# A change to a kernel

A Trainium2 kernel in Tile. Each change is traced through the code before it is run; then its result is given, and at the end why.

## The inputs

From the reference program:

~~~python
kernel_name = 'mk_cond_resid_d1_seqx_r2_c37050'
_drawn_inputs = setup_inputs
def setup_inputs(seed: int=0):
    np.random.seed(seed)
    _w = jnp.asarray
    def _rec_inputs():
        import jax
        import jax.numpy as jnp
        _rk = jax.random.key(seed)
        x = 7.22e-05 + 1 * jax.random.normal(jax.random.fold_in(_rk, 1), (8, 512, 1024), jnp.float32)
        _lenS = 512 - jax.random.randint(jax.random.fold_in(_rk, 7), (8,), 0, max(1, 512 // 4) + 1, jnp.int32)
        _lenS2 = 512 - jax.random.randint(jax.random.fold_in(_rk, 8), (8,), 0, max(1, 512 // 4) + 1, jnp.int32)
        cond_2048 = jax.random.bernoulli(jax.random.fold_in(_rk, 11), 0.5063, (8, 1024)).astype(jnp.float32)
        return (x, cond_2048)
    x, cond_2048 = _rec_inputs()
    def _L0_cond_setup():
        import jax, jax.numpy as jnp
        import numpy as np
        NH = 8
        NEG = -1e+30
        key = jax.random.key(seed)
        k1, k2, k3, k4 = jax.random.split(key, 4)
        B, D, T = (4, 512, 1024)
        x = jax.random.normal(k1, (B, D, T), dtype=jnp.float32)
        mask = jax.random.randint(k2, (B, T), 0, 2).astype(jnp.float32)
        lim = float(np.sqrt(6.0 / (D + D)))
        Wq = jax.random.uniform(k3, (D, D), dtype=jnp.float32, minval=-lim, maxval=lim)
        Wo = jax.random.uniform(k4, (D, D), dtype=jnp.float32, minval=-lim, maxval=lim)
        return {'x': x, 'mask': mask, 'Wq': Wq, 'Wo': Wo}
    _L0_cond_all = _L0_cond_setup()
    _L0_cond_in = {k: v for k, v in _L0_cond_all.items() if k in ('Wq', 'Wo')}
    del _L0_cond_all
    return {'x': x, 'cond_2048': cond_2048, 'L0_cond_Wq': _L0_cond_in['Wq'], 'L0_cond_Wo': _L0_cond_in['Wo']}
def setup_inputs(seed=0):
    import zlib
    import numpy as np
    out = dict(_drawn_inputs(seed))
    spreads = {}
    factors = {}
    for name, (base, spread) in spreads.items():
        noise = np.random.default_rng([zlib.crc32(name.encode()), seed]).standard_normal(out[name].shape)
        drawn = base * np.exp(spread * noise) if base else spread * noise
        out[name] = jnp.asarray(drawn.astype(out[name].dtype))
    for name, factor in factors.items():
        out[name] = (out[name] * factor).astype(out[name].dtype)
    return out
~~~

## The kernel

This version passes the check below.

~~~python
import math
from collections import deque
from contextlib import ExitStack
import concourse.bass as bass
import concourse.tile as tile
from concourse import mybir
from concourse.masks import make_identity
from concourse._compat import with_exitstack
F32 = mybir.dt.float32
AF = mybir.ActivationFunctionType
ALU = mybir.AluOpType
PSUM = bass.MemoryType.PSUM
DRAM = bass.MemoryType.DRAM
NH = 8
NEG = -1e30
BIG = 3.0e38
Q = 32
@with_exitstack
def kernel_body(
    ctx: ExitStack,
    tc: tile.TileContext,
    x: bass.AP,
    mask: bass.AP,
    wq: bass.AP,
    wo: bass.AP,
    out: bass.AP,
):
    nc = tc.nc
    B, D, T = x.shape
    P = 128
    DK = D // NH
    SCALE = 1.0 / math.sqrt(DK)
    ND = D // P
    NT = T // P
    NB = 512
    NN = T // NB
    G = NB // P
    A = P // Q
    const = ctx.enter_context(tc.tile_pool(name="const", bufs=1))
    sb = ctx.enter_context(tc.tile_pool(name="sb", bufs=2))
    ps = ctx.enter_context(tc.tile_pool(name="ps", bufs=2, space=PSUM))
    dr = ctx.enter_context(tc.tile_pool(name="dr", bufs=2, space=DRAM))
    ident = const.tile([P, P], F32, name="ident")
    make_identity(nc, ident)
    wqT = const.tile([P, ND, D], F32, name="wqT")
    woT = const.tile([P, ND, D], F32, name="woT")
    def bank(name):
        return ps.tile([P, NB], F32, tag="t", name=name, bufs=4)
    xs, cqs, ncs, npens = {}, {}, {}, {}
    def load_batch(b):
        xs[b] = []
        for c in range(ND):
            xt = sb.tile([P, T], F32, tag="x", name=f"x_{b}_{c}", bufs=ND)
            nc.sync.dma_start(xt, x[b, c * P : (c + 1) * P, :])
            xs[b].append(xt)
    def load_mask(b):
        cq = sb.tile([P, NT], F32, tag="cq", name=f"cq_{b}")
        with nc.allow_non_contiguous_dma(reason="a column of the mask"):
            nc.sync.dma_start(cq, mask[b].rearrange("(t p) -> p t", p=P))
        n = sb.tile([P, NB], F32, tag="nc", name=f"nc_{b}")
        for r in range(2):
            nc.sync.dma_start(
                n[r * DK : (r + 1) * DK, :],
                mask[b, r * NB : (r + 1) * NB].partition_broadcast(DK),
            )
        nc.gpsimd.tensor_scalar(n, n, -SCALE, None, ALU.mult)
        npen = sb.tile([P, T], F32, tag="npen", name=f"npen_{b}")
        nc.sync.dma_start(npen, mask[b].partition_broadcast(P))
        nc.gpsimd.tensor_scalar(npen, npen, -1.0, NEG, ALU.add, ALU.mult)
        cqs[b], ncs[b], npens[b] = cq, n, npen
    def load_weights(w, nm):
        wn = sb.tile([P, ND, D], F32, tag="r", name=f"{nm}_n")
        nc.sync.dma_start(wn, w.rearrange("(c p) d -> p c d", p=P))
        return wn
    def turn_weights(wn, wT, nm):
        for dc in range(ND):
            pt = bank(f"{nm}_t{dc}")
            for ec in range(ND):
                nc.tensor.transpose(
                    pt[:, ec * P : (ec + 1) * P], wn[:, ec, dc * P : (dc + 1) * P], ident
                )
            if dc % 2:
                nc.scalar.copy(wT[:, dc, :], pt)
            else:
                nc.vector.tensor_copy(wT[:, dc, :], pt)
    q2s, k2s, v4s = {}, {}, {}
    def prep_tasks(b, pr):
        nm = f"{b}_{pr}"
        qT = sb.tile([P, T], F32, tag="qT", name=f"qT_{nm}", bufs=1)
        def project(n):
            cols = slice(n * NB, (n + 1) * NB)
            pq = bank(f"pq_{nm}_{n}")
            for dc in range(ND):
                nc.tensor.matmul(
                    pq,
                    wqT[:, dc, pr * P : (pr + 1) * P],
                    xs[b][dc][:, cols],
                    start=(dc == 0),
                    stop=(dc == ND - 1),
                )
            nc.scalar.copy(qT[:, cols], pq)
            if n < NN - 1:
                return
            for h in range(2):
                rows = slice(h * DK, (h + 1) * DK)
                q2 = sb.tile([P, T], F32, tag="q2", name=f"q2_{nm}_{h}", bufs=3)
                nc.sync.dma_start(q2[0:DK, :], qT[rows, :])
                nc.sync.dma_start(q2[DK:P, 0:NB], qT[rows, NB:T])
                nc.sync.dma_start(q2[DK:P, NB:T], qT[rows, 0:NB])
                k2 = sb.tile([P, NB], F32, tag="k2", name=f"k2_{nm}_{h}", bufs=3)
                nc.gpsimd.tensor_tensor(k2, q2[:, 0:NB], ncs[b], ALU.mult)
                q2s[b, pr, h], k2s[b, pr, h] = q2, k2
        def values():
            v = sb.tile([P, T], F32, tag="v", name=f"v_{nm}", bufs=1)
            nc.vector.transpose(
                v.rearrange("p (j b) -> p b j", j=Q), qT.rearrange("p (b j) -> p b j", j=Q)
            )
            vds[b, pr] = dr.tile([P, T], F32, tag="vd", name=f"vd_{nm}", bufs=3)
            nc.sync.dma_start(vds[b, pr], v)
        return [lambda n=n: project(n) for n in range(NN)] + [values]
    vds = {}
    def spread(b, pr, h):
        if (b, pr) not in vds:
            return
        v4 = sb.tile([P, DK, T // Q], F32, tag="v4", name=f"v4_{b}_{pr}_{h}", bufs=2)
        for a in range(A):
            nc.sync.dma_start(
                v4[a * Q : (a + 1) * Q, :, :].rearrange("i (d j) b -> i d (j b)", d=2),
                vds[b, pr][h * DK : (h + 1) * DK, :].rearrange("(d i) n -> i d n", i=Q),
            )
        v4s[b, pr, h] = v4
    es, rs, sums, ris, tes, rbs, cTs, avs = {}, {}, {}, {}, {}, {}, {}, {}
    def scores(u):
        b, pr, h, c = u
        nm = "%d_%d_%d_%d" % u
        q2, k2 = q2s[b, pr, h], k2s[b, pr, h]
        s = ps.tile([P, T], F32, tag="s", name=f"s_{nm}")
        for r in range(2):
            at = (c * P + r * NB) % T
            nc.tensor.matmul(
                s[:, r * NB : (r + 1) * NB],
                q2[r * DK : (r + 1) * DK, at : at + P],
                k2[r * DK : (r + 1) * DK, :],
                start=True,
                stop=True,
            )
        if c == 0:
            sums[b, pr, h] = sb.tile([P, NT], F32, tag="sum", name=f"sum_{nm}")
            rs[b, pr, h] = sb.tile([P, T // Q, NT, Q], F32, tag="r", name=f"r_{nm}")
        e = sb.tile([P, T], F32, tag="e", name=f"e_{nm}", bufs=4)
        least = sb.tile([P, 1], F32, tag="least", name=f"least_{nm}", bufs=4)
        nc.vector.tensor_tensor_reduce(
            e, s, npens[b], cqs[b][:, c : c + 1], BIG, ALU.add, ALU.min, least
        )
        nc.scalar.activation(
            e, e, AF.Exp, bias=least, scale=-1.0, accum_out=sums[b, pr, h][:, c : c + 1]
        )
        es[u] = e
    def turn(u):
        b, pr, h, c = u
        nc.vector.transpose(
            rs[b, pr, h][:, :, c, :], es.pop(u).rearrange("p (b j) -> p b j", j=Q)
        )
    def invert(head):
        ris[head] = sb.tile([P, NT], F32, tag="ri", name="ri_%d_%d_%d" % head)
        nc.vector.reciprocal(ris[head], sums.pop(head))
    def shares(head):
        b, pr, h = head
        nm = "%d_%d_%d" % head
        ri = ris.pop(head)
        pt = bank(f"pr_{nm}")
        nc.tensor.transpose(pt[:NT, :P], ri, ident)
        rt = sb.tile([NT, P], F32, tag="rt", name=f"rt_{nm}")
        nc.scalar.copy(rt, pt[:NT, :P])
        row = dr.tile([NT, P], F32, tag="row", name=f"row_{nm}")
        nc.sync.dma_start(row, rt)
        if h == 0:
            rbs[b, pr] = sb.tile([P, T], F32, tag="rb", name=f"rb_{nm}", bufs=1)
        nc.sync.dma_start(
            rbs[b, pr][h * DK : (h + 1) * DK, :],
            row.rearrange("t p -> (t p)").partition_broadcast(DK),
        )
    def attend(head, part):
        b, pr, h = head
        nm = "%d_%d_%d" % head
        v4, r = v4s[head], rs[head]
        if part == 0:
            avs[head] = [bank(f"av_{nm}_{a}") for a in range(A)]
        av = avs[head]
        for g in range(part * A // 2, (part + 1) * A // 2):
            for t in range(NT):
                m = t % 2
                for a in range(A):
                    nc.tensor.matmul(
                        av[a][m * DK : (m + 1) * DK, 0 : NT * Q],
                        v4[a * Q : (a + 1) * Q, :, A * t + g],
                        r[a * Q : (a + 1) * Q, A * t + g, :, :].rearrange("p c j -> p (c j)"),
                        start=(g == 0 and t < 2),
                        stop=(g == A - 1 and t >= NT - 2),
                    )
        if part == 0:
            return
        rows = slice(h * DK, (h + 1) * DK)
        if h == 0:
            tes[b, pr] = [
                sb.tile([P, NT, A, Q], F32, tag=f"te{m}", name=f"te{m}_{nm}", bufs=1)
                for m in range(2)
            ]
            cTs[b, pr] = [
                sb.tile([P, NB], F32, tag="cT", name=f"cT_{nm}_{n}", bufs=10) for n in range(NN)
            ]
        te = tes[b, pr]
        for a in range(A):
            for m in range(2):
                nc.scalar.copy(
                    te[m][rows, :, a, :],
                    av[a][m * DK : (m + 1) * DK, 0 : NT * Q].rearrange("p (c j) -> p c j", j=Q),
                )
        del avs[head], rs[head]
        flat = [te[m].rearrange("p c a j -> p (c a j)") for m in range(2)]
        for n in range(NN):
            cols = slice(n * NB, (n + 1) * NB)
            nc.gpsimd.tensor_tensor(
                flat[0][rows, cols], flat[0][rows, cols], flat[1][rows, cols], ALU.add
            )
            nc.gpsimd.tensor_tensor(
                cTs[b, pr][n][rows, :], flat[0][rows, cols], rbs[b, pr][rows, cols], ALU.mult
            )
        if h == 1 and pr == ND - 1:
            outs.extend(lambda ec=ec, n=n: output(b, ec, n) for n in range(NN) for ec in range(ND))
    def output(b, ec, n):
        nm = f"{b}_{ec}_{n}"
        cols = slice(n * NB, (n + 1) * NB)
        xr = sb.tile([P, NB], F32, tag="xr", name=f"xr_{nm}")
        nc.sync.dma_start(xr, x[b, ec * P : (ec + 1) * P, cols])
        po = bank(f"po_{nm}")
        for dc in range(ND):
            nc.tensor.matmul(
                po,
                woT[:, dc, ec * P : (ec + 1) * P],
                cTs[b, dc][n],
                start=(dc == 0),
                stop=(dc == ND - 1),
            )
        o = sb.tile([P, NB], F32, tag="o", name=f"o_{nm}")
        nc.scalar.copy(o, po)
        nc.gpsimd.tensor_tensor(o, o, xr, ALU.add)
        nc.gpsimd.dma_start(out[b, ec * P : (ec + 1) * P, cols], o)
    order = [(b, pr) for b in range(B) for pr in range(ND)]
    heads = [(b, pr, h) for b, pr in order for h in range(2)]
    preps, outs = deque(), deque()
    with tc.manual_schedule():
        wqn = load_weights(wq, "wq")
        load_batch(0)
        load_mask(0)
        won = load_weights(wo, "wo")
        turn_weights(wqn, wqT, "wq")
        for task in prep_tasks(*order[0]):
            task()
        for h in range(2):
            spread(*order[0], h)
        turn_weights(won, woT, "wo")
        last = None
        for i in range(len(heads) + 1):
            head = heads[i] if i < len(heads) else None
            before = heads[i - 1] if i else None
            if head:
                b, pr, h = head
                if h == 0:
                    nxt = order.index((b, pr)) + 1
                    if nxt < len(order):
                        preps.extend(prep_tasks(*order[nxt]))
                elif pr == ND - 2 and b + 1 < B:
                    load_batch(b + 1)
                    load_mask(b + 1)
            for s in range(NT // 2):
                for c in (2 * s, 2 * s + 1):
                    if head:
                        scores((*head, c))
                    if last:
                        turn(last)
                        if last[3] == NT - 1:
                            invert(last[:3])
                    last = (*head, c) if head else None
                if s in (1, 2) and before:
                    attend(before, s - 1)
                    if s == 2 and order.index(before[:2]) + 1 < len(order):
                        spread(*order[order.index(before[:2]) + 1], before[2])
                if s in (0, 3):
                    if preps:
                        preps.popleft()()
                    if outs and not (head and head[2] == 0):
                        outs.popleft()()
                if s == 0 and before:
                    shares(before)
        while outs:
            outs.popleft()()
_INS = ['x', 'cond_2048', 'L0_cond_Wq', 'L0_cond_Wo']
_OUTS = [((8, 512, 1024), 'float32')]
def kernel(**inputs):
    import numpy as _np
    import concourse.bacc as _bacc
    import concourse.tile as _tile
    from concourse import mybir as _mybir
    from concourse.bass_utils import run_bass_kernel_spmd as _run
    nc = _bacc.Bacc("TRN2", target_bir_lowering=False, num_devices=1)
    arrays, args = {}, []
    for name in _INS:
        a = _np.ascontiguousarray(inputs[name])
        arrays[f"in_{name}_dram"] = a
        args.append(nc.dram_tensor(f"in_{name}_dram", a.shape, _mybir.dt.from_np(a.dtype), kind="ExternalInput").ap())
    for i, (shape, dtype) in enumerate(_OUTS):
        dt = _mybir.dt.from_np(_np.dtype(dtype))
        args.append(nc.dram_tensor(f"out_{i}_dram", shape, dt, kind="ExternalOutput").ap())
    with _tile.TileContext(nc) as tc:
        kernel_body(tc, *args)
    r = _run(nc, [arrays], core_ids=[0])
    got = tuple(r.results[0][f"out_{i}_dram"] for i in range(len(_OUTS)))
    return got[0]
~~~

## The check

Each version is built for the chip and then run in the instruction-level simulator with its race detector on. The run must end, and the outputs must be finite and agree with the reference within bounds. A version can fail by a data race, a semaphore race, a deadlock, NaN or inf, wrong values, a read of memory that it has not written, or a refusal by the build. The simulator fills memory that was never written with NaN and refuses most reads of bytes that still belong to an earlier tile. Tile gives a tile its slot at its first write; tiles of one tag take their slots in the order in which the code first writes them, while other ready work may be reordered; a deadlock over slots is found when the kernel is built. The race detector takes semaphore waits and drains, with what follows from them, as order. Queue order serves between TensorE's matmuls and transposes, except in the row-tile case below; on another engine it does not order a compute instruction's write after an earlier compute instruction's read, whatever the distance. It also counts as data races, when nothing orders them, two engines on one PSUM bank and 32-partition quadrant, reads included; two matmuls from different row tiles of one tiling mode into one bank and quadrant; and two Pool instructions in which different Q7 cores both read or both write the same 16 partitions, the cores being counted from each operand's start partition. A wait on an engine's compute instruction covers its earlier compute instructions. Most reads of SBUF or PSUM bytes last written under another tensor's name are refused, padding included.

## Change 1, to the kernel above

~~~diff
--- before.py
+++ after.py
@@ -34,6 +34,8 @@
     NT = T // P
     NB = 512
     NN = T // NB
+    NF = D // DK
+    W = NB // 2
     G = NB // P
     A = P // Q
     const = ctx.enter_context(tc.tile_pool(name="const", bufs=1))
@@ -42,32 +44,41 @@
     dr = ctx.enter_context(tc.tile_pool(name="dr", bufs=2, space=DRAM))
     ident = const.tile([P, P], F32, name="ident")
     make_identity(nc, ident)
-    wqT = const.tile([P, ND, D], F32, name="wqT")
-    woT = const.tile([P, ND, D], F32, name="woT")
+    wqT = const.tile([P, NF, D], F32, name="wqT")
+    woT = const.tile([P, NF, D], F32, name="woT")
+    ris = [const.tile([P, Q], F32, name=f"ri_{i}") for i in range(2)]
+    for ri in ris:
+        nc.gpsimd.memset(ri, 1.0)
     def bank(name):
         return ps.tile([P, NB], F32, tag="t", name=name, bufs=4)
     xs, cqs, ncs, npens = {}, {}, {}, {}
     def load_batch(b):
         xs[b] = []
-        for c in range(ND):
-            xt = sb.tile([P, T], F32, tag="x", name=f"x_{b}_{c}", bufs=ND)
-            nc.sync.dma_start(xt, x[b, c * P : (c + 1) * P, :])
+        for c in range(NF):
+            xt = sb.tile([P, NB], F32, tag="x", name=f"x_{b}_{c}", bufs=NF)
+            for r in range(NN):
+                nc.sync.dma_start(
+                    xt[r * DK : (r + 1) * DK, :],
+                    x[b, c * DK : (c + 1) * DK, r * NB : (r + 1) * NB],
+                )
             xs[b].append(xt)
     def load_mask(b):
         cq = sb.tile([P, NT], F32, tag="cq", name=f"cq_{b}")
         with nc.allow_non_contiguous_dma(reason="a column of the mask"):
             nc.sync.dma_start(cq, mask[b].rearrange("(t p) -> p t", p=P))
-        n = sb.tile([P, NB], F32, tag="nc", name=f"nc_{b}")
+        npen = sb.tile([P, T], F32, tag="npen", name=f"npen_{b}")
+        nc.sync.dma_start(npen, mask[b].partition_broadcast(P))
+        nc.gpsimd.tensor_scalar(npen, npen, -1.0, NEG, ALU.add, ALU.mult)
+        cqs[b], npens[b] = cq, npen
+    def load_key_mask(b):
+        n = sb.tile([P, NB], F32, tag="nc", name=f"nc_{b}", bufs=1)
         for r in range(2):
             nc.sync.dma_start(
                 n[r * DK : (r + 1) * DK, :],
                 mask[b, r * NB : (r + 1) * NB].partition_broadcast(DK),
             )
         nc.gpsimd.tensor_scalar(n, n, -SCALE, None, ALU.mult)
-        npen = sb.tile([P, T], F32, tag="npen", name=f"npen_{b}")
-        nc.sync.dma_start(npen, mask[b].partition_broadcast(P))
-        nc.gpsimd.tensor_scalar(npen, npen, -1.0, NEG, ALU.add, ALU.mult)
-        cqs[b], ncs[b], npens[b] = cq, n, npen
+        ncs[b] = n
     def load_weights(w, nm):
         wn = sb.tile([P, ND, D], F32, tag="r", name=f"{nm}_n")
         nc.sync.dma_start(wn, w.rearrange("(c p) d -> p c d", p=P))
@@ -79,37 +90,47 @@
                 nc.tensor.transpose(
                     pt[:, ec * P : (ec + 1) * P], wn[:, ec, dc * P : (dc + 1) * P], ident
                 )
-            if dc % 2:
-                nc.scalar.copy(wT[:, dc, :], pt)
-            else:
-                nc.vector.tensor_copy(wT[:, dc, :], pt)
-    q2s, k2s, v4s = {}, {}, {}
+            for h in range(2):
+                for r in range(2):
+                    dst = wT[r * DK : (r + 1) * DK, 2 * dc + h, :]
+                    src = pt[h * DK : (h + 1) * DK, :]
+                    if r:
+                        nc.scalar.copy(dst, src)
+                    else:
+                        nc.vector.tensor_copy(dst, src)
+    qds, q2s, k2s, v4s = {}, {}, {}, {}
+    def load_head(b, pr, h):
+        if pr == 0 and h == 0:
+            load_key_mask(b)
+        q2 = sb.tile([P, T], F32, tag="q2", name=f"q2_{b}_{pr}_{h}")
+        k2 = sb.tile([P, NB], F32, tag="k2", name=f"k2_{b}_{pr}_{h}")
+        qd = qds[b, pr][h * DK : (h + 1) * DK, :]
+        nc.sync.dma_start(q2[0:DK, :], qd)
+        nc.sync.dma_start(q2[DK:P, 0:NB], qd[:, NB:T])
+        nc.sync.dma_start(q2[DK:P, NB:T], qd[:, 0:NB])
+        nc.gpsimd.tensor_tensor(k2, q2[:, 0:NB], ncs[b], ALU.mult)
+        q2s[b, pr, h], k2s[b, pr, h] = q2, k2
     def prep_tasks(b, pr):
         nm = f"{b}_{pr}"
         qT = sb.tile([P, T], F32, tag="qT", name=f"qT_{nm}", bufs=1)
-        def project(n):
-            cols = slice(n * NB, (n + 1) * NB)
-            pq = bank(f"pq_{nm}_{n}")
-            for dc in range(ND):
-                nc.tensor.matmul(
-                    pq,
-                    wqT[:, dc, pr * P : (pr + 1) * P],
-                    xs[b][dc][:, cols],
-                    start=(dc == 0),
-                    stop=(dc == ND - 1),
-                )
-            nc.scalar.copy(qT[:, cols], pq)
-            if n < NN - 1:
-                return
-            for h in range(2):
-                rows = slice(h * DK, (h + 1) * DK)
-                q2 = sb.tile([P, T], F32, tag="q2", name=f"q2_{nm}_{h}", bufs=3)
-                nc.sync.dma_start(q2[0:DK, :], qT[rows, :])
-                nc.sync.dma_start(q2[DK:P, 0:NB], qT[rows, NB:T])
-                nc.sync.dma_start(q2[DK:P, NB:T], qT[rows, 0:NB])
-                k2 = sb.tile([P, NB], F32, tag="k2", name=f"k2_{nm}_{h}", bufs=3)
-                nc.gpsimd.tensor_tensor(k2, q2[:, 0:NB], ncs[b], ALU.mult)
-                q2s[b, pr, h], k2s[b, pr, h] = q2, k2
+        def project(i):
+            cols = slice(i * W, (i + 1) * W)
+            pq = [bank(f"pq_{nm}_{i}_{r}") for r in range(NN)]
+            for c in range(NF):
+                for r in range(NN):
+                    rows = slice(r * DK, (r + 1) * DK)
+                    nc.tensor.matmul(
+                        pq[r][:, :W],
+                        wqT[rows, c, pr * P : (pr + 1) * P],
+                        xs[b][c][rows, cols],
+                        start=(c == 0),
+                        stop=(c == NF - 1),
+                    )
+            for r in range(NN):
+                nc.scalar.copy(qT[:, r * NB + i * W : r * NB + (i + 1) * W], pq[r][:, :W])
+            if i == 1:
+                qds[b, pr] = dr.tile([P, T], F32, tag="qd", name=f"qd_{nm}", bufs=3)
+                nc.sync.dma_start(qds[b, pr], qT)
         def values():
             v = sb.tile([P, T], F32, tag="v", name=f"v_{nm}", bufs=1)
             nc.vector.transpose(
@@ -117,7 +138,7 @@
             )
             vds[b, pr] = dr.tile([P, T], F32, tag="vd", name=f"vd_{nm}", bufs=3)
             nc.sync.dma_start(vds[b, pr], v)
-        return [lambda n=n: project(n) for n in range(NN)] + [values]
+        return [lambda i=i: project(i) for i in range(2)] + [values]
     vds = {}
     def spread(b, pr, h):
         if (b, pr) not in vds:
@@ -129,7 +150,7 @@
                 vds[b, pr][h * DK : (h + 1) * DK, :].rearrange("(d i) n -> i d n", i=Q),
             )
         v4s[b, pr, h] = v4
-    es, rs, sums, ris, tes, rbs, cTs, avs = {}, {}, {}, {}, {}, {}, {}, {}
+    es, rs, sums, rbs, cTs, avs = {}, {}, {}, {}, {}, {}
     def scores(u):
         b, pr, h, c = u
         nm = "%d_%d_%d_%d" % u
@@ -147,7 +168,7 @@
         if c == 0:
             sums[b, pr, h] = sb.tile([P, NT], F32, tag="sum", name=f"sum_{nm}")
             rs[b, pr, h] = sb.tile([P, T // Q, NT, Q], F32, tag="r", name=f"r_{nm}")
-        e = sb.tile([P, T], F32, tag="e", name=f"e_{nm}", bufs=4)
+        e = sb.tile([P, T], F32, tag="e", name=f"e_{nm}", bufs=3)
         least = sb.tile([P, 1], F32, tag="least", name=f"least_{nm}", bufs=4)
         nc.vector.tensor_tensor_reduce(
             e, s, npens[b], cqs[b][:, c : c + 1], BIG, ALU.add, ALU.min, least
@@ -158,28 +179,33 @@
         es[u] = e
     def turn(u):
         b, pr, h, c = u
+        r = rs[b, pr, h].rearrange("p (n m) c j -> p n m c j", m=2)[:, :, :, c, :]
+        other = Q * ((c + NT // 2) % NT - c)
+        pattern = [list(d) for d in r.ap]
+        pattern[2][0] += other
         nc.vector.transpose(
-            rs[b, pr, h][:, :, c, :], es.pop(u).rearrange("p (b j) -> p b j", j=Q)
+            bass.AP(r.tensor, r.offset, pattern),
+            es.pop(u).rearrange("p (n m j) -> p n m j", m=2, j=Q),
         )
     def invert(head):
-        ris[head] = sb.tile([P, NT], F32, tag="ri", name="ri_%d_%d_%d" % head)
-        nc.vector.reciprocal(ris[head], sums.pop(head))
-    def shares(head):
         b, pr, h = head
         nm = "%d_%d_%d" % head
-        ri = ris.pop(head)
-        pt = bank(f"pr_{nm}")
-        nc.tensor.transpose(pt[:NT, :P], ri, ident)
-        rt = sb.tile([NT, P], F32, tag="rt", name=f"rt_{nm}")
-        nc.scalar.copy(rt, pt[:NT, :P])
+        ri = ris[h]
+        nc.vector.reciprocal(ri[:, :NT], sums.pop(head))
+        rt = sb.tile([P, Q], F32, tag="rt", name=f"rt_{nm}")
+        nc.vector.transpose(rt, ri)
         row = dr.tile([NT, P], F32, tag="row", name=f"row_{nm}")
-        nc.sync.dma_start(row, rt)
-        if h == 0:
-            rbs[b, pr] = sb.tile([P, T], F32, tag="rb", name=f"rb_{nm}", bufs=1)
-        nc.sync.dma_start(
-            rbs[b, pr][h * DK : (h + 1) * DK, :],
-            row.rearrange("t p -> (t p)").partition_broadcast(DK),
-        )
+        for a in range(A):
+            nc.sync.dma_start(row[:, a * Q : (a + 1) * Q], rt[a * Q : a * Q + NT, :])
+        rb = sb.tile([P, NB], F32, tag="rb", name=f"rb_{nm}", bufs=1)
+        for r in range(NN):
+            nc.sync.dma_start(
+                rb[r * DK : (r + 1) * DK, :],
+                row[r * NT // 2 : (r + 1) * NT // 2, :]
+                .rearrange("t p -> (t p)")
+                .partition_broadcast(DK),
+            )
+        rbs[head] = rb
     def attend(head, part):
         b, pr, h = head
         nm = "%d_%d_%d" % head
@@ -187,65 +213,62 @@
         if part == 0:
             avs[head] = [bank(f"av_{nm}_{a}") for a in range(A)]
         av = avs[head]
-        for g in range(part * A // 2, (part + 1) * A // 2):
-            for t in range(NT):
-                m = t % 2
+        for t in range(NT):
+            for m in range(2):
+                k = A * t + 2 * part + m
                 for a in range(A):
                     nc.tensor.matmul(
                         av[a][m * DK : (m + 1) * DK, 0 : NT * Q],
-                        v4[a * Q : (a + 1) * Q, :, A * t + g],
-                        r[a * Q : (a + 1) * Q, A * t + g, :, :].rearrange("p c j -> p (c j)"),
-                        start=(g == 0 and t < 2),
-                        stop=(g == A - 1 and t >= NT - 2),
+                        v4[a * Q : (a + 1) * Q, :, k],
+                        r[a * Q : (a + 1) * Q, k, :, :].rearrange("p c j -> p (c j)"),
+                        start=(part == 0 and t == 0),
+                        stop=(part == 1 and t == NT - 1),
                     )
         if part == 0:
             return
-        rows = slice(h * DK, (h + 1) * DK)
-        if h == 0:
-            tes[b, pr] = [
-                sb.tile([P, NT, A, Q], F32, tag=f"te{m}", name=f"te{m}_{nm}", bufs=1)
-                for m in range(2)
-            ]
-            cTs[b, pr] = [
-                sb.tile([P, NB], F32, tag="cT", name=f"cT_{nm}_{n}", bufs=10) for n in range(NN)
-            ]
-        te = tes[b, pr]
+        te = sb.tile([P, NT, A, Q], F32, tag="te", name=f"te_{nm}", bufs=1)
         for a in range(A):
-            for m in range(2):
-                nc.scalar.copy(
-                    te[m][rows, :, a, :],
-                    av[a][m * DK : (m + 1) * DK, 0 : NT * Q].rearrange("p (c j) -> p c j", j=Q),
+            nc.scalar.copy(
+                te[:, :, a, :], av[a][:, 0 : NT * Q].rearrange("p (c j) -> p c j", j=Q)
+            )
+        del avs[head], rs[head]
+        te = te.rearrange("p c a j -> p (c a j)")
+        tx = sb.tile([P, NB], F32, tag="tx", name=f"tx_{nm}", bufs=1)
+        nc.sync.dma_start(tx[0:DK, :], te[DK:P, NB:T])
+        nc.sync.dma_start(tx[DK:P, :], te[0:DK, NB:T])
+        nc.gpsimd.tensor_tensor(tx, tx, te[:, 0:NB], ALU.add)
+        cTs[head] = []
+        for i in range(2):
+            cols = slice(i * W, (i + 1) * W)
+            cT = sb.tile([P, W], F32, tag="cT", name=f"cT_{nm}_{i}", bufs=20)
+            nc.gpsimd.tensor_tensor(cT, tx[:, cols], rbs[head][:, cols], ALU.mult)
+            cTs[head].append(cT)
+        del rbs[head]
+        if h == 1 and pr == ND - 1:
+            outs.extend(lambda ec=ec, i=i: output(b, ec, i) for i in range(2) for ec in range(ND))
+    def output(b, ec, i):
+        nm = f"{b}_{ec}_{i}"
+        x3 = x[b, ec * P : (ec + 1) * P, :].rearrange("p (r t) -> p r t", r=NN)
+        o3 = out[b, ec * P : (ec + 1) * P, :].rearrange("p (r t) -> p r t", r=NN)
+        cols = slice(i * W, (i + 1) * W)
+        xr = sb.tile([P, NN, W], F32, tag="xr", name=f"xr_{nm}")
+        nc.sync.dma_start(xr, x3[:, :, cols])
+        po = [bank(f"po_{nm}_{r}") for r in range(NN)]
+        for f in range(NF):
+            for r in range(NN):
+                rows = slice(r * DK, (r + 1) * DK)
+                nc.tensor.matmul(
+                    po[r][:, :W],
+                    woT[rows, f, ec * P : (ec + 1) * P],
+                    cTs[b, f // 2, f % 2][i][rows, :],
+                    start=(f == 0),
+                    stop=(f == NF - 1),
                 )
-        del avs[head], rs[head]
-        flat = [te[m].rearrange("p c a j -> p (c a j)") for m in range(2)]
-        for n in range(NN):
-            cols = slice(n * NB, (n + 1) * NB)
-            nc.gpsimd.tensor_tensor(
-                flat[0][rows, cols], flat[0][rows, cols], flat[1][rows, cols], ALU.add
-            )
-            nc.gpsimd.tensor_tensor(
-                cTs[b, pr][n][rows, :], flat[0][rows, cols], rbs[b, pr][rows, cols], ALU.mult
-            )
-        if h == 1 and pr == ND - 1:
-            outs.extend(lambda ec=ec, n=n: output(b, ec, n) for n in range(NN) for ec in range(ND))
-    def output(b, ec, n):
-        nm = f"{b}_{ec}_{n}"
-        cols = slice(n * NB, (n + 1) * NB)
-        xr = sb.tile([P, NB], F32, tag="xr", name=f"xr_{nm}")
-        nc.sync.dma_start(xr, x[b, ec * P : (ec + 1) * P, cols])
-        po = bank(f"po_{nm}")
-        for dc in range(ND):
-            nc.tensor.matmul(
-                po,
-                woT[:, dc, ec * P : (ec + 1) * P],
-                cTs[b, dc][n],
-                start=(dc == 0),
-                stop=(dc == ND - 1),
-            )
-        o = sb.tile([P, NB], F32, tag="o", name=f"o_{nm}")
-        nc.scalar.copy(o, po)
+        o = sb.tile([P, NN, W], F32, tag="o", name=f"o_{nm}")
+        for r in range(NN):
+            nc.scalar.copy(o[:, r, :], po[r][:, :W])
         nc.gpsimd.tensor_tensor(o, o, xr, ALU.add)
-        nc.gpsimd.dma_start(out[b, ec * P : (ec + 1) * P, cols], o)
+        nc.gpsimd.dma_start(o3[:, :, cols], o)
     order = [(b, pr) for b in range(B) for pr in range(ND)]
     heads = [(b, pr, h) for b, pr in order for h in range(2)]
     preps, outs = deque(), deque()
@@ -258,6 +281,8 @@
         for task in prep_tasks(*order[0]):
             task()
         for h in range(2):
+            load_head(*order[0], h)
+        for h in range(2):
             spread(*order[0], h)
         turn_weights(won, woT, "wo")
         last = None
@@ -266,6 +291,8 @@
             before = heads[i - 1] if i else None
             if head:
                 b, pr, h = head
+                if i and i + 1 < len(heads):
+                    load_head(*heads[i + 1])
                 if h == 0:
                     nxt = order.index((b, pr)) + 1
                     if nxt < len(order):
@@ -291,8 +318,6 @@
                         preps.popleft()()
                     if outs and not (head and head[2] == 0):
                         outs.popleft()()
-                if s == 0 and before:
-                    shares(before)
         while outs:
             outs.popleft()()
 _INS = ['x', 'cond_2048', 'L0_cond_Wq', 'L0_cond_Wo']
~~~

### Trace

Sizes: B=8, D=512, T=1024, DK=64, ND=4, NT=8, NB=512, NN=2, A=4, Q=32, NF=8, W=256.

**1. The hunks.**
- `wqT`, `woT` become [128,8,512]; new `ris`, two [128,32] tiles, memset on Pool.
- `load_batch`: 8 tiles [128,512], time halves on partition halves. `nc` moves to `load_key_mask`, `bufs=1`.
- `turn_weights`: four 64-partition copies out of `pt`, VectorE for r=0, ScalarE for r=1.
- `load_head`: `q2`, `k2` (bufs 2) from DRAM `qd`. `project`: two banks, 64-row tiles.
- `e` bufs 3.
- `turn`: hand-built output pattern. `invert` absorbs `shares`; `rb` [128,512], bufs 1.
- `attend`: new k order and flags; `te`, `tx`, `cT` [128,256] bufs 20. `output`: two banks, 64-row tiles.
- Schedule: `load_head` calls added, `shares` removed.

**2. SBUF per partition, KiB.** Const: ident 0.5, weights 32, ris 0.25, together 32.75. Pool sb: x 16, npen 8, nc 2, r (32·8·32·4 B = 32) ×2 = 64, q2 8, k2 4, qT 4, v 4, v4 (8) ×2 = 16, e 12, rb 2, te 4, tx 2, cT 20, xr 4, o 4, together 174. Sum 206.75 = 211,712 B. Small tags: cq 2×32, sum 2×32, least 4×4, rt 2×128, 400 B. Total 212,112 B. The Trainium skill, "SBUF — State Buffer", gives about 208 KiB usable, 212,992 B. Margin a few hundred bytes. With every small slot rounded to 128 B the small tags take 1,280 B, total 212,992 B, right at about 208 KiB. It fits by the first count; the worse reading is too close to the limit to call. PSUM: 4 banks of `t`, 2×2 of `s`, 8 as before.

**3. `turn_weights`.** Do two engines collide on `pt`? For h=0 both read `pt[0:64]`, same bank and quadrants. The accesses belong to one tile, and Tile's bank tracker serializes same-bank pairs of two engines within a tensor. Starts are 0 or 64. `pt[d', e] = W[e, dc·128+d']`, so `wT[r half, 2dc+h, e] = W[e, (2dc+h)·64+i]`, written in both halves for all 8 chunks.

**4. `project`.** r=0 contracts partitions 0–63 into `pq[0]`, r=1 partitions 64–127 into `pq[1]`: each row tile has its own tile, so its own bank. `xs[b][c][r half]` holds x[c·64+i, r·512+t]. i=0 fills qT columns 0:256 and 512:768, i=1 fills 256:512 and 768:1024. The `qd` DMA follows `if i == 1`, after all four. Reuse of a bank by another row tile waits on the earlier tile's ScalarE copy.

**5. Emission order of `load_head`.** Prologue loads heads 0 and 1; i=0 skips by `if i and`. During an h=0 head, s=0 and s=3 pop `project(0)`, `project(1)`; the h=1 head then calls `load_head` for the next pair, and `qds` exists. `q2` of head i+1 takes the slot of head i−1, whose scores were all emitted in iteration i−1. At i=7, head (0,3,1), `load_head(1,0,0)` rewrites `nc`; the last reader, `k2` of (0,3,1), was emitted at i=6. `load_batch(1)` comes at (0,2,1), after both projections of (0,3) at (0,2,0). No slot waits on later code.

**6. `turn` pattern.** Steps of `r` after slicing c: n 512, m 256, j 1, offset c·32. `pattern[2]` is m. c=0: other = 128, m=1 lands at key block 2n+1, slot 4. c=3: slot 7, highest element 96+15·512+384+31 = 8191, the row's last. c=4: other = −128, step 128, offset 128+128 = 256, block 2n+1, slot 0. c=7: slot 3. All steps stay positive and inside the partition. Even blocks hold slot c, odd blocks slot (c+4)%8; over c=0..7 every slot is written once. The pattern has three free dims, as does the input. Whether the hand-built `bass.AP` keeps its dependency tracking is left open here; it names the same tensor and offset.

**7. `attend` accumulation.** k = 4t+2·part+m covers 0..31 once, parity m. Do the two `start` matmuls in one bank clear each other? m=0 writes partitions 0–63, m=1 writes 64–127. The Trainium skill, "PSUM — Partial Sum Buffer", states that a first matmul clears bits only on the quadrants it writes, so the groups are independent. Both start at part 0, t=0. Row tile a writes only `av[a]`.

**8. The sum.** `te[0:64]` holds even-key sums, slot c = query chunk c. `te[64:128]` holds odd-key sums, slot s = chunk (s+4)%8. Column = s·128+a·32+j. Top half: `tx[0:DK] = te[DK:P, NB:T]`, odd sums for chunks 0–3, plus `te[0:64, 0:512]`, even sums for chunks 0–3. Bottom half: `te[0:DK, NB:T]`, even sums for chunks 4–7, plus `te[64:128, 0:512]`, odd sums for chunks 4–7. `tx` half r is tokens r·512.. complete. The copy reads `av[a][:, 0:256]`, all written.

**9. `invert`.** `ri[:, :8]` is the reciprocal; columns 8:32 hold the memset 1.0, so the transpose reads written bytes. `rt[a·32+c, j] = ri[a·32+j, c]`, and `row[c, a·32+j]` is the factor of token c·128+a·32+j. `r * NT // 2` gives 0 and 4: rows 0:4 to the top of `rb`, 4:8 to the bottom, matching `tx`. `rb` with one slot: `invert(head i−1)` is emitted at s=0 of iteration i, read at s=2, rewritten at s=0 of i+1. In the final trip `last` is still set at s=0, so the last head is inverted. `ris[h]` is written and read on VectorE as a tracked tile, so Tile places the waits.

**10. Pool instructions.** The `tx` add, `cT` multiply, `k2`, `o` add and memsets all span partitions 0–127 from start 0, so each core keeps its own 16 partitions. No operand is in PSUM; partition swaps go by DMA.

**11. `cT` slots.** A batch writes 16. Batch 0's last is written at i=8, s=2. Outputs pop twice per h=1 head: two at i=9, two at i=11 (all column half 0, freeing 8 slots by s=3), two at i=13, two at i=15. Batch 1 writes two tiles at each of i=9, 10 (live 20), then at i=11, s=2 a 21st is needed, while the fourth half-0 output is emitted at i=11, s=3. Recount: the extension happens at i=8, s=2; i=8 is h=0, so no pop; i=9 pops at s=0, s=3; i=11 pops at s=0, s=3. Batch 1's head (1,0,0) is i=8, attended at i=9; (1,0,1) at i=10; (1,1,0) at i=11, s=2. So tile 21 is first written by Pool at i=11, s=2, with 20 live. Every half-0 tile of batch 0 is read by `output(0,3,0)`, emitted afterwards at s=3.

**12. Is that a deadlock?** The passing code has the same count halved: 10 slots, 8 per batch, two per pair allocated, written by the h=0 head. Pair (1,0) at i=9 makes 10 live, pair (1,1) first writes at i=11, s=2, the 11th, before the fourth n=0 output. It passes, so the scheduler lets that output go ahead. What blocks it now? Its matmuls need two `t` banks and batch-0 `cT`s, its copies are on ScalarE; the `av` banks are freed by the `te` copies, earlier. The slots free when the matmuls finish, without Pool. `project`/`values` before it need no Pool result. The stalled Pool write resumes, and no cycle forms.

**13. `output`.** f = 2·pr+h matches `cTs[b, f//2, f%2]` and `woT` chunk f; row half r goes to `po[r]`, tokens r·512+i·256, as in `x3` and `o3`.

**14. Weighing.** No certain fault appears. Residual risks, in build order: the SBUF total at the limit, the `cT` stall of steps 11–12, the hand-built pattern. The riskiest new access is the write in `turn`, closed by `other = Q * ((c + NT // 2) % NT - c)` and the two `tx` DMAs that undo it. The version is expected to pass.

Verdict before the run: it passes the check (chance of passing: 66 in 100).

### Result

The version passed the check. It also gave the right result on a Trainium2 chip.

## Why change 1 passed

A near version deadlocked:

~~~text
DeadlockException: Deadlock detected!
Tile nc_1_1423 (needed by I-1424, InstDMACopy from kernel.py::71) is waiting for a slot of tag 'nc' of pool 'sb' (bufs=1); all of that tag's slots are held by nc_0_107.
Tile te_0_2_1_1881 (needed by I-1882, InstTensorCopy from kernel.py::227) is waiting for a slot of tag 'te' of pool 'sb' (bufs=1); all of that tag's slots are held by te_0_2_0_1627.
Tile pq_1_0_1_0_1915 (needed by I-1917, InstMatmult from kernel.py::118) is waiting for a slot of tag 't' of pool 'ps' (bufs=4); all of that tag's slots are held by av_0_2_1_0_1733, av_0_2_1_1_1734, av_0_2_1_2_1735, av_0_2_1_3_1736.
[cut]
~~~

From that version to this one:

~~~diff
--- before.py
+++ after.py
@@ -67,4 +67,9 @@
         with nc.allow_non_contiguous_dma(reason="a column of the mask"):
             nc.sync.dma_start(cq, mask[b].rearrange("(t p) -> p t", p=P))
+        npen = sb.tile([P, T], F32, tag="npen", name=f"npen_{b}")
+        nc.sync.dma_start(npen, mask[b].partition_broadcast(P))
+        nc.gpsimd.tensor_scalar(npen, npen, -1.0, NEG, ALU.add, ALU.mult)
+        cqs[b], npens[b] = cq, npen
+    def load_key_mask(b):
         n = sb.tile([P, NB], F32, tag="nc", name=f"nc_{b}", bufs=1)
         for r in range(2):
@@ -74,8 +79,5 @@
             )
         nc.gpsimd.tensor_scalar(n, n, -SCALE, None, ALU.mult)
-        npen = sb.tile([P, T], F32, tag="npen", name=f"npen_{b}")
-        nc.sync.dma_start(npen, mask[b].partition_broadcast(P))
-        nc.gpsimd.tensor_scalar(npen, npen, -1.0, NEG, ALU.add, ALU.mult)
-        cqs[b], ncs[b], npens[b] = cq, n, npen
+        ncs[b] = n
     def load_weights(w, nm):
         wn = sb.tile([P, ND, D], F32, tag="r", name=f"{nm}_n")
@@ -99,4 +101,6 @@
     qds, q2s, k2s, v4s = {}, {}, {}, {}
     def load_head(b, pr, h):
+        if pr == 0 and h == 0:
+            load_key_mask(b)
         q2 = sb.tile([P, T], F32, tag="q2", name=f"q2_{b}_{pr}_{h}")
         k2 = sb.tile([P, NB], F32, tag="k2", name=f"k2_{b}_{pr}_{h}")
~~~

The fragile place is tag `nc`, which the change cuts to `bufs=1`. Its single slot is freed only after the last `k2` multiply of the batch, which `load_head(0,3,1)` emits at i=6. The line `if pr == 0 and h == 0: load_key_mask(b)` places the next batch's write at i=7, after that reader.

The near version loaded `n` inside `load_mask(b + 1)`, called under `elif pr == ND - 2`, at head (0,2,1), i=5. The message names the result: `nc_1_1423` waits for the slot held by `nc_0_107`. The reader that frees it likely could not run, because its `q2` DMAs come later on the `nc.sync` queue inside `tc.manual_schedule()`. The other waits fit as consequences. `te_0_2_0_1627` is read by `tx` DMAs emitted after the stalled load, so `te_0_2_1_1881` gets no slot, the four `av_0_2_1` banks are not copied out, and `pq_1_0_1_0_1915` waits.

The rule comes from the code and the message: in a manually ordered kernel, a single-slot tile must not be written ahead of work on the same queue that the previous tile's last reader needs. The original kernel also loaded `n` in `load_mask` at i=5, but there `project` had emitted the batch's last `k2` multiply earlier, at i=4, and the tag had the pool's `bufs=2`. The version passed in the simulator and, separately, gave the right result on a chip.

The trace in hindsight. Step 5 decided it: `load_head(1,0,0)` rewrites `nc` at i=7, after the last reader at i=6. Its closing words, "No slot waits on later code", are false: the 21st `cT` tile, written at i=11, s=2, waits on `output(0,3,0)`, emitted at s=3, as step 11 found. Step 12 guessed that "the scheduler lets that output go ahead"; its sound ground is that the freeing matmuls need no result of the stalled Pool write. Step 6 rested on left-out lines for dependency tracking, and step 2 on assumed slot rounding. The result settles all three doubts of step 14: the space fits, the `cT` stall resolves, and the hand-built pattern gives right values. Step 14 did not rank `nc` among the risks.

To carry over. When a change lowers a tag's `bufs` in a manually ordered kernel, find the trip that emits the next tile's first write and the trip that emits the old tile's last reader. If the write comes first, check whether that reader or its inputs sit behind it on the same queue.
